# Pool-engine setup of the attention layers: waits around the constant tables, the rows of ones and the first layer norm

A Trainium2 kernel in raw Bass, reviewed for correctness before it was run.

## The reference

~~~python
import numpy as np
import jax
import jax.numpy as jnp
def _softmax(x, axis=-1):
    return jax.nn.softmax(x, axis=axis)
def _gelu(x):
    return jax.nn.gelu(x, approximate=True)
def _silu(x):
    return jax.nn.silu(x)
def _sigmoid(x):
    return jax.nn.sigmoid(x)
def _layernorm(x, axis=-1, eps=1e-05):
    m = jnp.mean(x, axis=axis, keepdims=True)
    v = jnp.var(x, axis=axis, keepdims=True)
    return (x - m) / jnp.sqrt(v + eps)
def _scatter_add(tgt, idx, src, axis=0):
    return tgt.at[idx].add(src)
def _segment_sum(src, seg, n):
    return jax.ops.segment_sum(src, seg, n)
kernel_name = 'mk_xattn_seq_d2_seqx_r4_04728d'
def setup_inputs(seed: int=0):
    np.random.seed(seed)
    _w = jnp.asarray
    def _rec_inputs():
        import jax
        import jax.numpy as jnp
        _rk = jax.random.key(seed)
        x = -0.0005146 + 1 * jax.random.normal(jax.random.fold_in(_rk, 1), (16, 256, 512), jnp.float32)
        _lenS = 256 - jax.random.randint(jax.random.fold_in(_rk, 7), (16,), 0, max(1, 256 // 4) + 1, jnp.int32)
        _lenS2 = 256 - jax.random.randint(jax.random.fold_in(_rk, 8), (16,), 0, max(1, 256 // 4) + 1, jnp.int32)
        _ctx_2048P = jax.random.normal(jax.random.fold_in(_rk, 11), (16, 16, 512), jnp.float32)
        _ctx_2048c = jax.random.dirichlet(jax.random.fold_in(_rk, 511), 0.3 * jnp.ones((16,), jnp.float32), (16, 256))
        _ctx_2048t = jnp.einsum('bsk,bkd->bsd', _ctx_2048c, _ctx_2048P)
        _ctx_2048t = _ctx_2048t * jax.lax.rsqrt(jnp.mean(jnp.square(_ctx_2048t)) + 1e-12) * 0.953939
        ctx_2048 = -0.000392918 + 0.999932 * (_ctx_2048t + 0.3 * jax.random.normal(jax.random.fold_in(_rk, 611), (16, 256, 512), jnp.float32))
        _validS = jnp.arange(256)[None, :] < _lenS[:, None]
        _validS2 = jnp.arange(256)[None, :] < _lenS2[:, None]
        _causal = jnp.tril(jnp.ones((256, 256), dtype=bool))
        mask_BxS2_ik0 = jnp.where(jnp.broadcast_to(_validS2[:, :], (16, 256)), 0, 1).astype(jnp.int32)
        mask_BxS2_bf1 = jnp.ones((16, 256), dtype=bool)
        return (x, ctx_2048, mask_BxS2_ik0, mask_BxS2_bf1)
    x, ctx_2048, mask_BxS2_ik0, mask_BxS2_bf1 = _rec_inputs()
    def _L0_xattn_setup():
        import jax, jax.numpy as jnp
        import numpy as np
        B, P, K, H, NH = (4, 512, 64, 512, 16)
        DH = H // NH
        EPS = 1e-06
        def rmsnorm(x, w):
            var = jnp.mean(jnp.square(x), axis=-1, keepdims=True)
            return x * jax.lax.rsqrt(var + EPS) * w
        key = jax.random.key(seed)
        ks = jax.random.split(key, 12)
        s = 0.02
        return {'x': jax.random.normal(ks[0], (B, P, H), jnp.float32), 'latents': jax.random.normal(ks[1], (B, K, H), jnp.float32), 'attention_mask': jax.random.randint(ks[2], (B, P), 0, 2, jnp.int32), 'q_w': s * jax.random.normal(ks[3], (H, H), jnp.float32), 'q_b': jnp.zeros((H,), jnp.float32), 'kv_w': s * jax.random.normal(ks[4], (H, 2 * H), jnp.float32), 'kv_b': jnp.zeros((2 * H,), jnp.float32), 'out_w': s * jax.random.normal(ks[5], (H, H), jnp.float32), 'out_b': jnp.zeros((H,), jnp.float32), 'postnorm_w': jnp.ones((H,), jnp.float32), 'mlp_w1': s * jax.random.normal(ks[6], (H, 4 * H), jnp.float32), 'mlp_b1': jnp.zeros((4 * H,), jnp.float32), 'mlp_w2': s * jax.random.normal(ks[7], (4 * H, H), jnp.float32), 'mlp_b2': jnp.zeros((H,), jnp.float32)}
    _L0_xattn_all = _L0_xattn_setup()
    _L0_xattn_in = {k: v for k, v in _L0_xattn_all.items() if k in ('q_w', 'q_b', 'kv_w', 'kv_b', 'out_w', 'out_b', 'postnorm_w', 'mlp_w1', 'mlp_b1', 'mlp_w2', 'mlp_b2')}
    del _L0_xattn_all
    def _L1_xattn_setup():
        import jax, jax.numpy as jnp
        import numpy as np
        HIDDEN = 512
        HEADS = 16
        HEAD_DIM = HIDDEN // HEADS
        LN_EPS = 1e-05
        GATE_INIT = 0.5
        def _layer_norm(x, gamma, beta):
            mu = jnp.mean(x, axis=-1, keepdims=True)
            var = jnp.mean(jnp.square(x - mu), axis=-1, keepdims=True)
            return (x - mu) * jax.lax.rsqrt(var + LN_EPS) * gamma + beta
        key = jax.random.key(seed)
        ks = jax.random.split(key, 8)
        B, T_TEXT, T_AUDIO = (4, 512, 375)
        s = 0.02
        return {'hidden_states': jax.random.normal(ks[0], (B, T_TEXT, HIDDEN), jnp.float32), 'audio_kv': jax.random.normal(ks[1], (B, T_AUDIO, HIDDEN), jnp.float32), 'audio_attention_mask': jnp.ones((B, T_AUDIO), dtype=bool), 'Wq': jax.random.normal(ks[2], (HIDDEN, HIDDEN), jnp.float32) * s, 'Wk': jax.random.normal(ks[3], (HIDDEN, HIDDEN), jnp.float32) * s, 'Wv': jax.random.normal(ks[4], (HIDDEN, HIDDEN), jnp.float32) * s, 'Wo': jax.random.normal(ks[5], (HIDDEN, HIDDEN), jnp.float32) * s, 'ln_gamma': jnp.ones((HIDDEN,), jnp.float32), 'ln_beta': jnp.zeros((HIDDEN,), jnp.float32), 'gate': jnp.array([GATE_INIT], jnp.float32)}
    _L1_xattn_all = _L1_xattn_setup()
    _L1_xattn_in = {k: v for k, v in _L1_xattn_all.items() if k in ('Wq', 'Wk', 'Wv', 'Wo', 'ln_gamma', 'ln_beta', 'gate')}
    del _L1_xattn_all
    return {'x': x, 'ctx_2048': ctx_2048, 'mask_BxS2_ik0': mask_BxS2_ik0, 'mask_BxS2_bf1': mask_BxS2_bf1, 'L0_xattn_q_w': _L0_xattn_in['q_w'], 'L0_xattn_q_b': _L0_xattn_in['q_b'], 'L0_xattn_kv_w': _L0_xattn_in['kv_w'], 'L0_xattn_kv_b': _L0_xattn_in['kv_b'], 'L0_xattn_out_w': _L0_xattn_in['out_w'], 'L0_xattn_out_b': _L0_xattn_in['out_b'], 'L0_xattn_postnorm_w': _L0_xattn_in['postnorm_w'], 'L0_xattn_mlp_w1': _L0_xattn_in['mlp_w1'], 'L0_xattn_mlp_b1': _L0_xattn_in['mlp_b1'], 'L0_xattn_mlp_w2': _L0_xattn_in['mlp_w2'], 'L0_xattn_mlp_b2': _L0_xattn_in['mlp_b2'], 'L1_xattn_Wq': _L1_xattn_in['Wq'], 'L1_xattn_Wk': _L1_xattn_in['Wk'], 'L1_xattn_Wv': _L1_xattn_in['Wv'], 'L1_xattn_Wo': _L1_xattn_in['Wo'], 'L1_xattn_ln_gamma': _L1_xattn_in['ln_gamma'], 'L1_xattn_ln_beta': _L1_xattn_in['ln_beta'], 'L1_xattn_gate': _L1_xattn_in['gate']}
def reference(x, ctx_2048, mask_BxS2_ik0, mask_BxS2_bf1, L0_xattn_q_w, L0_xattn_q_b, L0_xattn_kv_w, L0_xattn_kv_b, L0_xattn_out_w, L0_xattn_out_b, L0_xattn_postnorm_w, L0_xattn_mlp_w1, L0_xattn_mlp_b1, L0_xattn_mlp_w2, L0_xattn_mlp_b2, L1_xattn_Wq, L1_xattn_Wk, L1_xattn_Wv, L1_xattn_Wo, L1_xattn_ln_gamma, L1_xattn_ln_beta, L1_xattn_gate):
    import jax
    import jax.numpy as jnp
    def _L0_xattn_ref(x, latents, attention_mask, q_w, q_b, kv_w, kv_b, out_w, out_b, postnorm_w, mlp_w1, mlp_b1, mlp_w2, mlp_b2):
        import jax, jax.numpy as jnp
        import numpy as np
        B, P, K, H, NH = (4, 512, 64, 512, 16)
        DH = H // NH
        EPS = 1e-06
        def rmsnorm(x, w):
            var = jnp.mean(jnp.square(x), axis=-1, keepdims=True)
            return x * jax.lax.rsqrt(var + EPS) * w
        b, p, _ = x.shape
        k_len = latents.shape[1]
        residual = latents
        h = jnp.concatenate([x, latents], axis=1)
        q = (latents @ q_w + q_b).reshape(b, k_len, NH, DH)
        kv = (h @ kv_w + kv_b).reshape(b, p + k_len, NH, DH, 2)
        kmat, v = (kv[..., 0], kv[..., 1])
        attn = jnp.einsum('bkhd,bnhd->bhkn', q, kmat) / DH
        full_mask = jnp.concatenate([attention_mask.astype(bool), jnp.ones((b, k_len), bool)], axis=-1)
        attn = jnp.where(full_mask[:, None, None, :], attn, -jnp.inf)
        attn = jax.nn.softmax(attn.astype(jnp.float32), axis=-1).astype(q.dtype)
        attn_out = jnp.einsum('bhkn,bnhd->bkhd', attn, v).reshape(b, k_len, H)
        attn_out = attn_out @ out_w + out_b + residual
        out = rmsnorm(attn_out, postnorm_w)
        out = jax.nn.gelu(out @ mlp_w1 + mlp_b1) @ mlp_w2 + mlp_b2
        return out + residual
    def _L1_xattn_ref(hidden_states, audio_kv, audio_attention_mask, Wq, Wk, Wv, Wo, ln_gamma, ln_beta, gate):
        import jax, jax.numpy as jnp
        import numpy as np
        HIDDEN = 512
        HEADS = 16
        HEAD_DIM = HIDDEN // HEADS
        LN_EPS = 1e-05
        GATE_INIT = 0.5
        def _layer_norm(x, gamma, beta):
            mu = jnp.mean(x, axis=-1, keepdims=True)
            var = jnp.mean(jnp.square(x - mu), axis=-1, keepdims=True)
            return (x - mu) * jax.lax.rsqrt(var + LN_EPS) * gamma + beta
        B, Tt, D = hidden_states.shape
        Ta = audio_kv.shape[1]
        scale = HEAD_DIM ** (-0.5)
        a = _layer_norm(audio_kv, ln_gamma, ln_beta)
        Q = (hidden_states @ Wq.T).reshape(B, Tt, HEADS, HEAD_DIM).transpose(0, 2, 1, 3)
        K = (a @ Wk.T).reshape(B, Ta, HEADS, HEAD_DIM).transpose(0, 2, 1, 3)
        V = (a @ Wv.T).reshape(B, Ta, HEADS, HEAD_DIM).transpose(0, 2, 1, 3)
        scores = jnp.einsum('bhtd,bhsd->bhts', Q, K) * scale
        mask = audio_attention_mask[:, None, None, :]
        scores = jnp.where(mask, scores, jnp.float32(-jnp.inf))
        attn = jax.nn.softmax(scores, axis=-1)
        out = jnp.einsum('bhts,bhsd->bhtd', attn, V)
        out = out.transpose(0, 2, 1, 3).reshape(B, Tt, D)
        out = out @ Wo.T
        return hidden_states + jnp.tanh(gate) * out
    x = _L0_xattn_ref(ctx_2048, x, mask_BxS2_ik0, L0_xattn_q_w, L0_xattn_q_b, L0_xattn_kv_w, L0_xattn_kv_b, L0_xattn_out_w, L0_xattn_out_b, L0_xattn_postnorm_w, L0_xattn_mlp_w1, L0_xattn_mlp_b1, L0_xattn_mlp_w2, L0_xattn_mlp_b2)
    x = _L1_xattn_ref(x, ctx_2048, mask_BxS2_bf1, L1_xattn_Wq, L1_xattn_Wk, L1_xattn_Wv, L1_xattn_Wo, L1_xattn_ln_gamma, L1_xattn_ln_beta, L1_xattn_gate)
    return x
_drawn_inputs = setup_inputs
def setup_inputs(seed=0):
    import zlib
    import numpy as np
    out = dict(_drawn_inputs(seed))
    spreads = {'L0_xattn_q_b': (0.0, 0.8),
     'L0_xattn_kv_b': (0.0, 0.763),
     'L0_xattn_out_b': (0.0, 1.152),
     'L0_xattn_postnorm_w': (1.0, 0.2),
     'L0_xattn_mlp_b1': (0.0, 0.1),
     'L0_xattn_mlp_b2': (0.0, 0.1),
     'L1_xattn_ln_gamma': (1.0, 0.6),
     'L1_xattn_ln_beta': (0.0, 0.8)}
    factors = {'L0_xattn_q_w': 8.0,
     'L0_xattn_kv_w': 8.0,
     'L0_xattn_out_w': 5.05,
     'L1_xattn_Wq': 8.0,
     'L1_xattn_Wk': 8.0}
    for name, (base, spread) in spreads.items():
        noise = np.random.default_rng([zlib.crc32(name.encode()), seed]).standard_normal(out[name].shape)
        drawn = base * np.exp(spread * noise) if base else spread * noise
        out[name] = jnp.asarray(drawn.astype(out[name].dtype))
    for name, factor in factors.items():
        out[name] = (out[name] * factor).astype(out[name].dtype)
    return out
~~~

## The kernel before

This version failed with a data race:

~~~text
RaceCondition: Serialization hazard (Pool instruction with Q7 core 6 writing SBUF partitions 96-111 then Pool instruction with Q7 core 0 writing SBUF partitions 96-111): the earlier instruction is Pool instruction #13 and engine Pool is only synchronized with Pool instructions through #12 when the current instruction issues; two Q7 cores both reading, or both writing, the same 16 SBUF partitions at the same time can corrupt data and hang the Pool engine (seen on trn2 hardware). Make the Pool engine wait for the earlier instruction's completion before it issues the current one.
Earlier instruction:
I-325 :  PL TensorScalarAffineSelect out=[dt.float32r@l0_spread_set:[[256, 128], [1, 256]]] in=[R[Pool_val_1065353216_326], dt.float32@l0_spread_set:[[256, 128], [1, 256]]] base=-24 pattern=[[-4, 2], [-1, 4], [0, 32]] channel_multiplier=1 compare_op=AluOpType.not_equal fill_value=nan  update:S[l0_const_made]++1
Current instruction:
I-328 :  PL Memset out=[dt.float32@l0_stack_set+1185792:[[12288, 3], [1, 6144]]] mode=Const constant=1065353216  update:S[l0_ones_made]++1
~~~

Parts that the change does not touch are left out, as marked.

~~~python
import concourse.bass as bass
from concourse import mybir
import itertools
from contextlib import ExitStack
F32 = mybir.dt.float32
F32R = mybir.dt.float32r
ALU = mybir.AluOpType
ACT = mybir.ActivationFunctionType
AXIS_X = mybir.AxisListType.X
P = 128
B = 16
S = 256
D = 512
FB = D // P
HEADS = 16
DH = D // HEADS
HG = P // DH
QT = S // P
HIDDEN = 4 * D
MB = HIDDEN // P
SPLIT = 3
MASK_ROW = SPLIT * DH
SHIFT_ROW = MASK_ROW + 1
ROWS_MAX = SHIFT_ROW
ROWS_ALL = SHIFT_ROW + 2
MASKED = -1.0e30
RMS_EPS = 1e-6
LN_EPS = 1e-5
CHUNK = 512
# ... lines 30 to 44 left out
def attention_layer(nc, layer, query_src, key_src, mask_src, weights, vectors, residual_src,
                    mask_rows, result, room, given, norm_room, ident, source_stored=None, load_ahead=None):
    first = layer == 0
    KEYS = 2 * S if first else S
    KB = KEYS // P
    KEY_COL = 0 if first else S
    SCALE = 1.0 / DH if first else DH ** -0.5
    STEPS = HEADS * (QT if first else 1)
    RING = 4
    PROBS = 5
    PSTEPS = FB * KB
    NT, NK, NQ = FB, FB, (FB // 2 if first else 0)
    ITEMS = NT + NK + NQ
    HALF = HEADS // 2
    HALVES = 2
    GROUPS = FB // HALVES
    WIDTH = S + KEYS
    Q_COLS, K_COLS = slice(0, S), slice(S, WIDTH)
    Q_HIGH, K_LOW = slice(0, S), slice(S, WIDTH)
    Q_LOW, K_HIGH = slice(WIDTH, WIDTH + S), slice(WIDTH + S, 2 * WIDTH)
    STACK_DMAS = HG * 4 + 1
    INV_ROW = 2 * HALF
    INV_LOW_ROW = INV_ROW + HALF
    SHIFT_ROWS = INV_LOW_ROW + HALF
    PLAIN_V = KB - 2
    MIXED = NT + NK - 1
    SLOT = [("share", 0)] + [("v", t) for t in range(PLAIN_V)] + [("item", k) for k in range(MIXED)]
    SLOTS = len(SLOT)
    RUN = 4
    AHEAD = RING if first else 0
    STEPS_AT_FIRST = [0, 0, 4, 4, 4, 4, 4, 4, 4, 4] if first else [0, 0, 2, 3, 3, 3, 3, 2]
    STEPS_IN_SLOT = [2, 4, 4, 2, 1, 2, 1, 4, 4, 4] if first else [2, 0, 2, 2, 2, 3, 3, 2]
    AFTER_T = SLOT.index(("item", NT))
    V_AHEAD = 1 if first else 2
    TURN_SLOT = AFTER_T
    SQUARE_SLOT, SCALE_SLOT, NORM_SLOT = 1, 3, TURN_SLOT + 1
# ... lines 81 to 88 left out
    with ctx:
        def sb(name, shape, dt=F32):
            return ctx.enter_context(nc.sbuf_tensor(f"l{layer}_{name}", shape, dt))
        def pb(name, shape):
            return ctx.enter_context(nc.psum_tensor(f"l{layer}_{name}", shape, F32))
        def sem(name):
            return given[name] if name in given else ctx.enter_context(nc.semaphore(f"l{layer}_{name}"))
# ... lines 96 to 138 left out
        o_ps = [pb(f"o_ps{n}", [P, D]) for n in range(2)]
        ident_made, const_made, ones_made = sem("ident_made"), sem("const_made"), sem("ones_made")
        raw_loaded = [sem(f"raw_loaded{n}") for n in range(2)]
        w_turned, w_high, w_low = sem("w_turned"), sem("w_high"), sem("w_low")
# ... lines 143 to 147 left out
        v_shared, v_done, v_copied = sem("v_shared"), sem("v_done"), sem("v_copied")
        ln_step, stats_done, ln_rstd_done, ln_scaled, ln_done = (
            sem(n) for n in ("ln_step", "stats_done", "ln_rstd_done", "ln_scaled", "ln_done"))
        stack_loaded = [sem(f"stack_loaded{h}") for h in range(HALVES)]
        scores_done, max_done, sum_done, shift_made, shift_turned, shift_copied = (
# ... lines 153 to 183 left out
                    n = FB * u + f
                    split_ops.append((u, score_ps[:, n % RING, :], [t[:, f, :] for t in w], scale))
        last_op_of = [max(n for n, op in enumerate(split_ops) if op[0] == u) for u in range(len(raw))]
        SPLITS = len(split_ops)
        T_ITEMS = [("item", k) for k in range(NT)]
        K_ITEMS = [("item", k) for k in range(NT, NT + NK)]
        Q_ITEMS = [("item", k) for k in range(NT + NK, ITEMS)]
        if first:
            SPLITS_OF_K, SPLITS_OF_Q, SPLITS_OF_V = 2, 5, 5
            FIRST = (T_ITEMS + [("split", n) for n in range(4)] + K_ITEMS[:2] + [("split", 4)] + K_ITEMS[2:] + Q_ITEMS
                     + [("split", 5)])
        else:
            SPLITS_OF_K = SPLITS_OF_Q = 2 * FB
            SPLITS_OF_V = 3 * FB
            FIRST = ([("split", n) for n in range(2 * FB)] + T_ITEMS + K_ITEMS
                     + [("split", n) for n in range(2 * FB, SPLITS)])
        def raw_view(u):
            return stage[u % 2].rearrange("p (f n) -> p f n", f=raw[u].shape[1])
        def steps_of(slot, a):
            at_first = isinstance(a, int) and a == 0
            counts, begun = (STEPS_AT_FIRST, 0) if at_first else (STEPS_IN_SLOT, AHEAD)
            return range(begun + sum(counts[:slot]), begun + sum(counts[:slot + 1]))
        def v_bank(t):
            return item_ps[t][:, :] if t < PLAIN_V else o_ps[t - PLAIN_V][:, :]
        def sums_later(slot):
            kind, n = SLOT[slot]
            return (kind == "item" and n < NT) or (kind == "share" and not first)
        def kind_of(slot, p, a):
            if not 0 <= slot < SLOTS:
                return None, None
            kind, n = SLOT[slot]
            return (kind, n) if (p if kind == "item" else a) is not None else (None, n)
        def vectors_to_load():
            def column(vec):
                return vec.rearrange("(f p) -> p f", p=P)
            if first:
                kvb = vectors["kv_b"].rearrange("(f p two) -> p f two", p=P, two=2)
                return [(bq[:, :], column(vectors["q_b"])), (bk[:, :], kvb[:, :, 0]), (bv[:, :], kvb[:, :, 1]),
                        (post_w[:, :], column(vectors["post_w"])),
                        (bo[:, :], vectors["out_b"].partition_broadcast(P))]
            return [(gamma[:, :], vectors["gamma"].partition_broadcast(P)), (beta[:, :], vectors["beta"].partition_broadcast(P)),
                    (gate[:, :], vectors["gate"].partition_broadcast(P))]
        VECTORS = 5 if first else 3
        CONSTS = 6
        ONES = 2 if first else 1
        def load_tokens(sp, b):
            sp.dma_start(tokens[:, 0:QT, :], x_view[b]).then_inc(tokens_loaded, 16)
            sp.dma_start(tokens[:, QT:2 * QT, :], c_view[b]).then_inc(tokens_loaded, 16)
        def move_stack(queue, half, j, slots):
            def move(slot, to_cols, src):
                heads = slice(HALF * half + j, HALF * (half + 1), HG)
                queue.dma_start(f32(stack[DH * slot:DH * (slot + 1), heads, to_cols]), f32(src)
                                ).then_inc(stack_loaded[half], 16)
            src = qk[DH * j:DH * (j + 1), GROUPS * half:GROUPS * (half + 1), :]
            if 0 in slots:
                move(0, Q_COLS, src[:, :, Q_HIGH])
                move(0, K_COLS, src[:, :, K_HIGH])
            if 1 in slots:
                move(1, slice(0, WIDTH), src[:, :, 0:WIDTH])
            if 2 in slots:
                move(2, slice(0, WIDTH), src[:, :, WIDTH:2 * WIDTH])
        def load_stacks(sp, b, half, lows, slots_of):
            sp.dma_start(f32(stack[MASK_ROW:MASK_ROW + 1, HALF * half:HALF * (half + 1), K_COLS]),
                         mask_rows[bass.ds(b, 1), :].rearrange("o (h k) -> o h k", h=1).to_broadcast([1, HALF, KEYS])
                         ).then_inc(stack_loaded[half], 16)
            sp.wait_ge(low_done, lows)
            for j in range(HG):
                move_stack(sp, half, j, slots_of(half, j))
        SLOTS_OF_ACT = {} if first else {HG - 2: (1, 2), HG - 1: (0, 1, 2)}
        FIRST_OF_ACT = [(HG - 2, HG - 1), (HG - 2, HG - 1) if first else ()]
        def first_slots_of_sp(half, j):
            return () if j in FIRST_OF_ACT[half] else tuple(range(SPLIT))
        def slots_of_sp(half, j):
            behind = SLOTS_OF_ACT.get(j, ()) if half == HALVES - 1 else ()
            return tuple(slot for slot in range(SPLIT) if slot not in behind)
        block = ctx.enter_context(nc.Block())
        @block.sync
        def _(sp):
            def load_raw(u):
                sp.dma_start(raw_view(u), raw[u]).then_inc(raw_loaded[u % 2], 16)
            if first:
                load_tokens(sp, 0)
                load_raw(0)
                load_raw(1)
            with nc.allow_non_contiguous_dma(reason="per-feature vectors, once"):
                for dst, src in vectors_to_load():
                    sp.dma_start(dst, src).then_inc(vec_loaded, 16)
            sp.dma_start(mask_raw, mask_src).then_inc(mask_loaded, 16)
            if not first:
                sp.dma_start(mask_all, mask_src.partition_broadcast(P)).then_inc(mask_loaded, 16)
            for u in (3, 2) if first else (2, 3):
                sp.wait_ge(w_low if first else w_turned, last_op_of[u - 2] + 1)
                load_raw(u)
            if not first:
                sp.wait_ge(source_stored[0], source_stored[1])
            sp.wait_ge(mask_made, 1)
            sp.dma_start(mask_rows, mask_tile).then_inc(mask_stored, 16)
            sp.wait_ge(mask_stored, 16)
            sp.wait_ge(ones_made, ONES)
            def iteration(p, a, prev):
                def load_rows():
                    at_least(sp, norm_turned if first else stored, a if first else 16 * a)
                    sp.dma_start(rows[:, :, :], res_view[a]).then_inc(rows_loaded, 16)
                if p is not None and not (isinstance(p, int) and p == B - 1):
                    sp.wait_ge(item_done, ITEMS * p + NT)
                    load_tokens(sp, p + 1)
                def load_shift(half):
                    sp.wait_ge(shift_copied, HALVES * a + half + 1)
                    for part in range(2):
                        sp.dma_start(
                            f32(stack[SHIFT_ROW + part:SHIFT_ROW + part + 1,
                                      HALF * half:HALF * (half + 1), Q_COLS]),
                            f32(shiftT[HALF * part:HALF * (part + 1), half:half + 1, :]),
                        ).then_inc(shift_loaded[half], 16)
                if a is not None:
                    load_shift(0)
                    load_rows()
                if first and prev is not None:
                    sp.wait_ge(nT_done, prev + 1)
                    sp.dma_start(result[prev], nT[:, :, :]).then_inc(stored, 16)
                if a is not None:
                    load_shift(1)
                if p is None and load_ahead is not None:
                    for half in range(HALVES):
                        sp.wait_ge(stack_loaded[half], 16 * STACK_DMAS * B)
                    sp.wait_ge(stored, 16 * 2)
                    load_ahead(sp)
                if p is not None:
                    for half in range(HALVES):
                        if a is not None:
                            sp.wait_ge(shifted_done, PSTEPS * a + PSTEPS // HALVES * (half + 1))
                        load_stacks(sp, p, half, ITEMS * p + NT + NK + half + 1 if first
                                    else ITEMS * p + NT + GROUPS * (half + 1),
                                    first_slots_of_sp if a is None else slots_of_sp)
                if a is not None and not first:
                    sp.wait_ge(rows_done, a + 1)
                    sp.dma_start(out_view[a], rows[:, :, :]).then_inc(stored, 16)
            iteration(0, None, None)
            iteration(1, 0, None)
            with sp.Fori(2, B - 1) as i:
                iteration(i, i - 1, i - 2)
            iteration(B - 1, B - 2, B - 3)
            iteration(None, B - 1, B - 2)
            if first:
                sp.wait_ge(nT_done, B)
                sp.dma_start(result[B - 1], nT[:, :, :]).then_inc(stored, 16)
            else:
                sp.wait_ge(stored, 16 * B)
        @block.gpsimd
        def _(pool):
            if first:
                make_identity(pool, ident, ident_made)
                pool.wait_ge(ident_made, 2)
            pool.memset(half_power[:, :], -0.5).then_inc(const_made, 1)
            pool.memset(eps[:, :], RMS_EPS if first else LN_EPS).then_inc(const_made, 1)
            def make_spread():
                pool.memset(f32(shiftT[:, :, :]), 0.0).then_inc(const_made, 1)
                pool.memset(f32(spread[:, :, :]), 0.0).then_inc(const_made, 1)
                spread_rows()
            def spread_rows():
                by_head = spread[:, :, :].rearrange("p g (j d) -> p g j d", j=HG)
                for n, row in enumerate((INV_ROW, INV_LOW_ROW)):
                    pool.wait_ge(const_made, n + 4)
                    pool.affine_select(out=by_head, in_=f32(by_head), compare_op=ALU.not_equal, fill=1.0, base=-row,
                                       pattern=[[-HG, GROUPS], [-1, HG], [0, DH]], channel_multiplier=1
                                       ).then_inc(const_made, 1)
            def ln_rstd(b):
                pool.wait_ge(stats_done, b + 1)
                for t in range(QT):
                    pool.tensor_tensor(stat[:, t, 1:2], stat[:, t, 1:2], eps[:, 0:1], ALU.add).then_inc(rstd_step, 1)
                pool.wait_ge(rstd_step, QT * (b + 1))
                for t in range(QT):
                    n = pool.tensor_tensor(stat[:, t, 2:3], stat[:, t, 1:2], half_power[:, 0:1], ALU.pow)
                n.then_inc(ln_rstd_done, 1)
                pool.wait_ge(ln_step, 2 * (b + 1))
                if isinstance(b, int) and b == 0:
                    pool.wait_ge(vec_loaded, 16 * VECTORS)
                for t in range(QT):
                    n = pool.tensor_tensor(tokens[:, QT + t, :], tokens[:, QT + t, :], gamma[:, :], ALU.mult)
                n.then_inc(ln_scaled, 1)
                pool.wait_ge(ln_scaled, b + 1)
                for t in range(QT):
                    n = pool.tensor_tensor(tokens[:, QT + t, :], tokens[:, QT + t, :], beta[:, :], ALU.add)
                n.then_inc(ln_done, 1)
            def iteration(p, a):
                if first and a is not None:
                    pool.wait_ge(rows_loaded, 16 * (a + 1))
                    for t in range(QT):
                        n = pool.tensor_tensor(rows[:, t, :], rows[:, t, :], bo[:, :], ALU.add)
                    n.then_inc(rows_biased, 1)
                    pool.wait_ge(mean_sq_done, a + 1)
                    pool.tensor_tensor(stat[:, :, 1], stat[:, :, 0], eps[:, :], ALU.add).then_inc(rstd_step, 1)
                    pool.wait_ge(rstd_step, a + 1)
                    for t in range(QT):
                        n = pool.tensor_tensor(stat[:, t, 2:3], stat[:, t, 1:2], half_power[:, 0:1], ALU.pow)
                    n.then_inc(rstd_done, 1)
                if not first and p is not None and not (isinstance(p, int) and p == B - 1):
                    ln_rstd(p + 1)
            if first:
                make_spread()
                pool.memset(f32(stack[MASK_ROW:ROWS_ALL, HALF:HEADS, :]), 1.0).then_inc(ones_made, 1)
                pool.wait_ge(vec_loaded, 16 * VECTORS)
            else:
                pool.wait_ge(const_made, 2)
                ln_rstd(0)
                make_spread()
                pool.memset(f32(stack[MASK_ROW:ROWS_ALL, :, :]), 1.0).then_inc(ones_made, 1)
            pool.wait_ge(const_made, CONSTS)
            iteration(0, None)
            with pool.Fori(1, B - 1) as i:
                iteration(i, i - 1)
            iteration(B - 1, B - 2)
            iteration(None, B - 1)
        @block.scalar
        def _(act):
            def split_high(n):
                u, src, (high, _low), scale = split_ops[n]
                if first:
                    act.wait_ge(raw_loaded[u % 2], 16 * (u // 2 + 1))
                else:
                    act.wait_ge(w_turned, n + 1)
                act.activation(high, src, ACT.Copy, scale=scale).then_inc(w_high, 1)
            def vectors_ready():
                act.wait_ge(vec_loaded, 16 * VECTORS)
                if first:
                    act.wait_ge(setup_step, 1)
                else:
                    act.activation(tanh_gate[:, :], gate[:, :], ACT.Tanh).then_inc(setup_step, 1)
            def high(b, k):
                act.wait_ge(item_done, ITEMS * b + k + 1)
                ps, done = item_ps[k % 2], ITEMS * b + k + 1
                if k < NT:
                    if not isinstance(b, int) or b > 0:
                        if k < FB - 1:
                            act.wait_ge(v_shared, (FB - 1) * (b - 1) + k + 1)
                        else:
                            act.wait_ge(v_done, KB * b)
                    n = act.activation(hT[0][:, k, :], ps[:, :], ACT.Copy)
                elif not first:
                    g = k - NT
                    at_least(act, stack_loaded[g // GROUPS], 16 * STACK_DMAS * b)
                    n = act.activation(qk[:, g, :].rearrange("p (n s) -> p n s", s=S)[:, 0:4:3, :],
                                       ps[:, :].rearrange("p (n s) -> p n s", s=S), ACT.Copy)
                elif k < NT + NK:
                    g = k - NT
                    at_least(act, stack_loaded[g // GROUPS], 16 * STACK_DMAS * b)
                    n = act.activation(qk[:, g, K_HIGH], ps[:, 0:KEYS], ACT.Identity, bias=bk[:, g:g + 1])
                else:
                    for i in range(2):
                        g = 2 * (k - NT - NK) + i
                        n = act.activation(qk[:, g, Q_HIGH], ps[:, S * i:S * (i + 1)], ACT.Identity, bias=bq[:, g:g + 1])
                n.then_inc(high_done, 1)
            def step_sum(a, k):
                act.wait_ge(max_done, STEPS * a + k + 1)
                for q in ([k % QT] if first else range(QT)):
                    h = k // QT if first else k
                    e = score_ps[:, k % RING, :] if first else score_ps[:, k % RING, S * q:S * (q + 1)]
                    m = act.activation(e, e, ACT.Exp, bias=neg_max[:, q, h:h + 1], accum_out=row_sum[:, q, h:h + 1])
                m.then_inc(sum_done, 1)
            def copy_shift(a, half):
                act.wait_ge(shift_turned, HALVES * a + half + 1)
                at_least(act, shift_loaded[half], 32 * a)
                act.activation(shiftT[0:SHIFT_ROWS, half, :], o_ps[half][0:SHIFT_ROWS, 0:S], ACT.Copy).then_inc(shift_copied, 1)
            def copy_inv(a, half):
                act.wait_ge(spread_done, HALVES * a + half + 1)
                at_least(act, o_norm_done, FB * a)
                if first and half == 0:
                    at_least(act, stored, 16 * a)
                act.activation(inv_sum[:, GROUPS * half:GROUPS * (half + 1), :].rearrange("p g s -> p (g s)"),
                               o_ps[half][:, :], ACT.Copy).then_inc(inv_copied, 1)
            def exps(a, s):
                act.wait_ge(shifted_done, PSTEPS * a + s + 1)
                if s >= PROBS:
                    act.wait_ge(pv_done, PSTEPS * a + s - PROBS + 1)
                act.activation(probs[:, s % PROBS, :].rearrange("p (a b) -> p a b", a=2),
                               score_ps[:, 2 * (s % 2):2 * (s % 2) + 2, :], ACT.Exp).then_inc(probs_ready, 1)
            def o_high(a, g):
                act.wait_ge(o_norm_done, FB * a + g + 1)
                at_least(act, out_done, a)
                if first:
                    n = act.activation(oT[0][:, g, :], o_norm[:, g % 2, :], ACT.Identity, bias=bv[:, g:g + 1])
                else:
                    n = act.activation(oT[0][:, g, :], o_norm[:, g % 2, :], ACT.Copy)
                n.then_inc(o_high_done, 1)
            def copy_v(b, t):
                act.wait_ge(v_done, KB * b + t + 1)
                at_least(act, pv_done, PSTEPS * b)
                act.activation(v[:, t, :], v_bank(t), ACT.Copy).then_inc(v_copied, 1)
            def second_pass_of_two_keys(p, a):
                exps(a, 0)
                copy_shift(a, 1)
                exps(a, 1)
                copy_inv(a, 0)
                exps(a, 2)
                copy_inv(a, 1)
                exps(a, 3)
                if p is not None:
                    high(p, MIXED)
                o_high(a, 0)
                exps(a, 4)
                o_high(a, 1)
                exps(a, 5)
                exps(a, 6)
                exps(a, 7)
                o_high(a, 2)
                o_high(a, 3)
                if p is not None:
                    act.wait_ge(shifted_done, PSTEPS * (a + 1))
                    act.wait_ge(low_done, ITEMS * (p + 1))
                    for j, slots in SLOTS_OF_ACT.items():
                        move_stack(act, HALVES - 1, j, slots)
            def second_pass_of_four_keys(p, a):
                exps(a, 0)
                copy_shift(a, 1)
                exps(a, 1)
                copy_inv(a, 0)
                exps(a, 2)
                copy_inv(a, 1)
                exps(a, 3)
                if p is not None:
                    high(p, MIXED)
                exps(a, 4)
                if p is not None:
                    high(p, MIXED + 1)
                exps(a, 5)
                exps(a, 6)
                o_high(a, 0)
                exps(a, 7)
                if p is not None:
                    high(p, MIXED + 2)
                exps(a, 8)
                exps(a, 9)
                exps(a, 10)
                o_high(a, 1)
                exps(a, 11)
                exps(a, 12)
                exps(a, 13)
                exps(a, 14)
                o_high(a, 2)
                exps(a, 15)
                o_high(a, 3)
                if p is not None:
                    for k in range(AHEAD):
                        step_sum(p, k)
            def iteration(p, a):
                for slot in range(SLOTS + 1):
                    kind, n = kind_of(slot - 1, p, a)
                    if kind == "item" and n >= NT:
                        high(p, n)
                    kind, n = kind_of(slot, p, a)
                    if kind == "item" and n < NT:
                        high(p, n)
                    if a is not None:
                        if TURN_SLOT == slot - 1:
                            copy_shift(a, 0)
                        if first and slot == AFTER_T:
                            for t in range(PLAIN_V, KB):
                                copy_v(a, t)
                        if 0 < slot <= AFTER_T and sums_later(slot - 1):
                            for k in steps_of(slot - 1, a):
                                step_sum(a, k)
                        if slot < SLOTS and not sums_later(slot):
                            for k in steps_of(slot, a):
                                step_sum(a, k)
                if a is not None:
                    if first:
                        second_pass_of_four_keys(p, a)
                    else:
                        second_pass_of_two_keys(p, a)
                elif p is not None:
                    for k in range(MIXED, ITEMS):
                        high(p, k)
            for kind, n in FIRST:
                if kind == "split":
                    split_high(n)
                else:
                    if n == NT:
                        vectors_ready()
                    high(0, n)
                    if first and n == ITEMS - 1:
                        for half in range(HALVES):
                            act.wait_ge(low_done, NT + NK + half + 1)
                            for j in FIRST_OF_ACT[half]:
                                move_stack(act, half, j, range(SPLIT))
                    if not first and n in (NT + 1, NT + 2):
                        act.wait_ge(low_done, NT + GROUPS)
                        move_stack(act, 0, FIRST_OF_ACT[0][n - NT - 1], range(SPLIT))
            iteration(1, 0)
            with act.Fori(2, B) as i:
                iteration(i, i - 1)
            iteration(None, B - 1)
        @block.vector
        def _(dve):
            def make_mask():
                dve.wait_ge(mask_loaded, 16 if first else 32)
                if first:
                    dve.memset(mask_tile[:, 0:S], 0.0)
                    dve.tensor_scalar(mask_tile[:, S:2 * S], mask_raw, 0.0, MASKED, ALU.is_equal, ALU.mult
                                      ).then_inc(mask_made, 1)
                else:
                    dve.tensor_scalar(mask_tile, mask_raw, 0.0, MASKED, ALU.is_equal, ALU.mult
                                      ).then_inc(mask_made, 1)
            def split_low(n):
                _u, src, (high, low), scale = split_ops[n]
                dve.wait_ge(w_high, n + 1)
                dve.scalar_tensor_tensor(low, src, scale, f32(high), ALU.mult, ALU.subtract).then_inc(w_low, 1)
            def vectors_ready():
                dve.wait_ge(vec_loaded, 16 * VECTORS)
# ... lines 592 to 770 left out
            if first:
                dve.memset(f32(stack[MASK_ROW:ROWS_ALL, 0:HALF, :]), 1.0).then_inc(ones_made, 1)
            for kind, n in FIRST:
                if not first and (kind, n) == ("split", 0):
# ... lines 775 to 804 left out
        def _(pe):
# ... lines 806 to 815 left out
            def item(b, a, k, step=None):
# ... lines 817 to 822 left out
                if k < NT:
                    if k == 0:
                        if first:
                            pe.wait_ge(tokens_loaded, 32 * (b + 1))
                        else:
                            pe.wait_ge(ln_done, b + 1)
                            pe.wait_ge(tokens_loaded, 32 * (b + 1))
                    for t in range(2 * QT):
# ... lines 831 to 1066 left out
            pe.wait_ge(w_low, SPLITS_OF_V)
            pe.wait_ge(const_made, CONSTS)
            iteration(1, 0, None)
            with pe.Fori(2, B) as i:
# ... lines 1071 to 1095 left out
def mlp(nc, nT, x, w1, b1, w2, b2, x1, room, rows, given, nT_stored, load_weights_ahead, load_tokens_ahead):
    CHUNKS = B * S // CHUNK
    PAIR = CHUNK // S
    TT = CHUNK // P
    LAG = 2
    HBUF = 3
# ... lines 1102 to 1105 left out
    with ctx:
        def sb(name, shape, dt=F32):
            return ctx.enter_context(nc.sbuf_tensor(f"mlp_{name}", shape, dt))
        def sem(name):
            return given[name] if name in given else ctx.enter_context(nc.semaphore(f"mlp_{name}"))
# ... lines 1111 to 1118 left out
        hidden_ps = [ctx.enter_context(nc.psum_tensor(f"mlp_hidden_ps{n}", [P, CHUNK], F32)) for n in range(4)]
        sum_ps = [ctx.enter_context(nc.psum_tensor(f"mlp_sum_ps{n}", [P, D], F32)) for n in range(TT)]
# ... lines 1121 to 1130 left out
        QUARTER = MB // FB
        UNITS = 2 * MB // QUARTER
# ... lines 1133 to 1282 left out
def build(nc, t, out):
    nT = nc.dram_tensor("norm_transposed", [B, P, FB, S], F32).ap()
    x1 = nc.dram_tensor("layer0_result", [B, S, D], F32).ap()
    mask_rows0 = nc.dram_tensor("mask_rows0", [B, 2 * S], F32).ap()
    mask_rows1 = nc.dram_tensor("mask_rows1", [B, S], F32).ap()
    with ExitStack() as ctx:
        def sem(name):
            return ctx.enter_context(nc.semaphore(name))
        room = ctx.enter_context(nc.sbuf_tensor("room", [P, 3, FB * CHUNK], F32))
        norm_room = ctx.enter_context(nc.sbuf_tensor("norm_room", [P, FB, S], F32))
        ident = ctx.enter_context(nc.sbuf_tensor("ident", [P, P], F32))
# ... lines 1294 to 1305 left out
        rows = ctx.enter_context(nc.sbuf_tensor("rows", [P, CHUNK // P, D], F32))
# ... lines 1307 to 1317 left out
INPUTS = ["x", "ctx_2048", "mask_BxS2_ik0", "mask_BxS2_bf1", "L0_xattn_q_w", "L0_xattn_q_b", "L0_xattn_kv_w",
# ... lines 1319 to 1321 left out
def kernel(**inputs):
# ... lines 1323 to 1327 left out
    for name in INPUTS:
# ... lines 1329 to 1332 left out
        tensors[name] = nc.dram_tensor(f"in_{name}", a.shape, mybir.dt.from_np(a.dtype), kind="ExternalInput").ap()
    out = nc.dram_tensor("out", [B, S, D], F32, kind="ExternalOutput").ap()
# ... lines 1335 to 1338 left out
~~~

## The change

The Pool engine fills its constant tables over all 128 partitions, then writes ones into three rows of `stack` that start at partition 96, where a different Q7 core does the writing. The change makes Pool wait for its own earlier instructions before that memset, and for the memset before it moves on to per-batch work. In the second layer it also waits for the first layer norm to finish before it builds the spread tables. The arithmetic is unchanged.

~~~diff
--- before.py
+++ after.py
@@ -380,16 +380,19 @@
                 if not first and p is not None and not (isinstance(p, int) and p == B - 1):
                     ln_rstd(p + 1)
             if first:
                 make_spread()
+                pool.wait_ge(const_made, CONSTS)
                 pool.memset(f32(stack[MASK_ROW:ROWS_ALL, HALF:HEADS, :]), 1.0).then_inc(ones_made, 1)
                 pool.wait_ge(vec_loaded, 16 * VECTORS)
             else:
                 pool.wait_ge(const_made, 2)
                 ln_rstd(0)
+                pool.wait_ge(ln_done, 1)
                 make_spread()
+                pool.wait_ge(const_made, CONSTS)
                 pool.memset(f32(stack[MASK_ROW:ROWS_ALL, :, :]), 1.0).then_inc(ones_made, 1)
-            pool.wait_ge(const_made, CONSTS)
+            pool.wait_ge(ones_made, 1)
             iteration(0, None)
             with pool.Fori(1, B - 1) as i:
                 iteration(i, i - 1)
             iteration(B - 1, B - 2)
~~~

## The check

The check is the build for the chip, then a run in the instruction-level simulator with its race detector on. The run must end, and the outputs must be finite and agree with the reference within bounds. The ways it can end:

A. it passes
B. a data race: two accesses to the same memory (SBUF, PSUM or DRAM) that nothing orders, a PSUM bank conflict among them
C. a semaphore race: a wait that different increments can meet, or an increment or clear that is not ordered with a wait and can change what the wait sees
D. deadlock or hang: instructions wait on each other for ever, whether the build finds the cycle, the simulator stops, or the run times out
E. NaN or inf turns up in an output or on the way
F. wrong values: finite, but they differ from the reference by more than the check allows
G. a read of memory that was never written or still holds another tile's data, or an access out of bounds
H. the build refuses the kernel: no space, an operand or instruction that the hardware rules do not allow, or a check of the builder such as low-precision accumulation
I. the chip stops the program with an error

## The review, before the run

**The reported hazard.** `MASK_ROW` is 3 * 32 = 96, so the memset of `stack[MASK_ROW:ROWS_ALL, ...]` covers partitions 96 to 98. The tool message says Q7 core 0 writes those, while core 6 serves them in a 128-partition instruction. The Trainium skill's GPSIMD Engine Reference says consecutive Pool instructions are no barrier between cores, so a completion wait is needed on both sides of this memset.

**Before the memset.** `const_made` is incremented by `half_power` (1), `eps` (2), `shiftT` (3), `spread` (4) and the two selects (5, 6). All six increments shown are on Pool. The selects wait for 4 and 5 (`n + 4`). The new `pool.wait_ge(const_made, CONSTS)` with `CONSTS = 6` therefore covers the last select, which is instruction #13 of the message. It waits only for work already issued, so it cannot block for ever. The reported pair is closed in both layers.

**Second layer, before and after.** `ln_done` gets its first increment from the final `beta` add in `ln_rstd(0)`, which is issued before `pool.wait_ge(ln_done, 1)`. There is no cycle. `ONES = 1` here, so Pool's memset is the only increment of `ones_made`. `pool.wait_ge(ones_made, 1)` then means exactly that the memset is complete, and `ln_rstd(1)` may follow.

**First layer, after the memset: the least trusted place.** `ONES = 2` here. Two engines increment `ones_made`:
- Vector: `dve.memset(f32(stack[MASK_ROW:ROWS_ALL, 0:HALF, :]), 1.0).then_inc(ones_made, 1)`
- Pool: the memset of `HALF:HEADS`, also `.then_inc(ones_made, 1)`

No visible line orders the two. The new wait, `pool.wait_ge(ones_made, 1)`, is shared by both layers and asks for 1. Either increment can supply that 1.

Each memset writes 8 * 768 = 6144 elements per partition. Vector's comes at the start of its program, while Pool first builds the identity, four memsets and two selects. The Vector increment is therefore likely to arrive first and release Pool with its own memset still in flight. The preceding wait on `vec_loaded` is met by DMAs and orders neither memset. Pool issuing its memset before the wait does not prove completion. The wait has no single meaning, which is a semaphore race.

The only older wait on this semaphore in the visible code, `sp.wait_ge(ones_made, ONES)`, asks for the full 2 in layer 0 and is sound. Other shared counters in view follow the same rule: `vec_loaded` at `16 * VECTORS`, `tokens_loaded` at 32 per batch, `stack_loaded` at whole multiples of `16 * STACK_DMAS`.

**Is there also a data race behind it?** In layer 0, `iteration(0, None)` issues nothing on Pool. The next Pool compute is the `rows` add, behind `pool.wait_ge(rows_loaded, 16 * (a + 1))`. SP issues that load only after `ones_made` reached 2. The memset is thus ordered before the add through SP, provided the detector carries order transitively. The bytes are probably safe, and the ambiguous wait is what remains to be reported.

**Other checks.**
- The Vector and Pool halves of `stack` are disjoint: heads 0 to 7 and 8 to 15.
- The mask-row loads write the same rows only after SP saw `ONES`.
- The other visible Pool operands either take all partitions or appear to start at partition 0, so their core mapping agrees.
- No value changes: the diff adds and moves waits only, so numerics, shapes, SBUF space and written regions are as before.
- Removing the trailing `const_made` wait loses nothing, because each branch now contains it.
- No wait exceeds its total, so a hang is unlikely.

Chances: A 14%, B 9%, C 72%, D 2%, E 0.5%, F 1%, G 0.5%, H 0.5%, I 0.5%.

Forecast: C

## The result

The version failed with a semaphore race.

~~~text
SemaphoreRace: Pool (I-333) waits for semaphore $110 l0_ones_made >= 1, which can be met by DVE (I-1047) (incremented it to 1) and also by Pool (I-329) (incremented it to 2): on hardware the wait may pass after either.
~~~

## The repair

A later version passed the same check. Against the failing version:

~~~diff
--- before.py
+++ after.py
@@ -385,19 +385,19 @@
                 pool.memset(f32(stack[MASK_ROW:ROWS_ALL, HALF:HEADS, :]), 1.0).then_inc(ones_made, 1)
                 pool.wait_ge(vec_loaded, 16 * VECTORS)
             else:
                 pool.wait_ge(const_made, 2)
                 ln_rstd(0)
                 pool.wait_ge(ln_done, 1)
                 make_spread()
                 pool.wait_ge(const_made, CONSTS)
                 pool.memset(f32(stack[MASK_ROW:ROWS_ALL, :, :]), 1.0).then_inc(ones_made, 1)
-            pool.wait_ge(ones_made, 1)
+            pool.wait_ge(ones_made, ONES)
             iteration(0, None)
             with pool.Fori(1, B - 1) as i:
                 iteration(i, i - 1)
             iteration(B - 1, B - 2)
             iteration(None, B - 1)
         @block.scalar
         def _(act):
             def split_high(n):
                 u, src, (high, _low), scale = split_ops[n]
~~~

## Why

**The fault.** In the first layer `ONES = 2 if first else 1` is 2, and two engines count on `ones_made`. Vector does so with `dve.memset(f32(stack[MASK_ROW:ROWS_ALL, 0:HALF, :]), 1.0).then_inc(ones_made, 1)`. Pool does so with its memset of `stack[MASK_ROW:ROWS_ALL, HALF:HEADS, :]`, which carries the same `.then_inc(ones_made, 1)`. The change then added `pool.wait_ge(ones_made, 1)` after the `if first:` / `else:` branches, so both layers share it.

**How the message comes about.** In the simulated run Vector's memset finished first and took the semaphore from 0 to 1 (I-1047). Pool's memset then took it from 1 to 2 (I-329). Pool's wait for 1 (I-333) is met by the first of these, whichever it is.

No visible line orders the two memsets. They write different heads of the same rows, and neither waits for the other. Had Pool finished first, the same wait would have meant that Pool's memset was complete. As run, Vector's memset brought the semaphore to 1, which says nothing about Pool's. The checker objects to this double meaning.

Program order does not rescue the wait. Pool issues its memset earlier, but the semaphore moves when the memset completes. The Trainium skill's GPSIMD Engine Reference says completion does not hold back the next Pool instruction, so a passed wait of 1 is not proof that the memset has ended.

**The repair.** One line changes: the wait becomes `pool.wait_ge(ones_made, ONES)`. In the first layer it asks for 2. Only two increments are visible and each adds 1, so 2 is reached only when both memsets are complete, in either order. The wait now has one meaning, and that meaning includes Pool's own memset. This is a cure, not a silencing: the order that the wait was added to give now exists. It is the same threshold that SP already used in `sp.wait_ge(ones_made, ONES)`.

In the second layer `ONES` is 1 and Pool's memset is the only increment shown, so the repair changes nothing there. The tool names `l0_ones_made`, which agrees.

The price is that Pool in the first layer also waits for Vector's memset. That it closes no cycle is shown by the later version passing.

**Lines that have nothing to do with it.** The two new `pool.wait_ge(const_made, CONSTS)` lines answer the earlier data race between the last `affine_select` and the memset. All six visible increments of `const_made` are on Pool and the wait asks for all six. `pool.wait_ge(ln_done, 1)` in the second layer is met by the `beta` add of `ln_rstd(0)`. All three stay unchanged in the version that passed.

**What is not settled.** No run shows whether the checker would have reported a data race on the rows of ones had it gone on past this error. No run tests whether `pool.wait_ge(ln_done, 1)` is needed. A separate semaphore for Pool's memset, waited for at 1, would also give the wait one meaning (not run).

## On a chip

On the chip the wait could pass while Pool's memset is still writing partitions 96 to 98, so it would not do its job. By the code, the bytes are probably still safe in the first layer: Pool's next visible compute is the `rows` add, behind `rows_loaded`, and SP issues that load only after `sp.wait_ge(ones_made, ONES)`. This rests on reading the code and on no chip run.

## The review in hindsight

The review named the fault and chose the right letter. The deciding step was to list every increment of `ones_made`, to see that `ONES` is 2 in the first layer while the shared wait asks for 1, and to conclude "Either increment can supply that 1." It also expected Vector's increment to land first, which is what the tool message shows.

It was useful, too, to keep apart the ambiguous wait and a possible data race behind it. Following `rows_loaded` back to SP's full wait gave a reason to put C well above B. The repair is the threshold that the review had already called sound in SP's wait.

## What to carry to other kernels

When a wait is added for an engine's own earlier instruction, list every increment of that semaphore on all engines and check that the threshold cannot be reached without the one that is meant. If several unordered engines count on it, consider the full total, after checking that none of those increments depends on the waiting engine going on, or give the instruction its own semaphore. Code shared by two configurations needs this count in each: here a threshold of 1 was right in the second layer and ambiguous in the first.
